# A change to a kernel

A Trainium2 kernel in raw Bass. Each change is traced through the code before it is run; then its result is given, and at the end why.

## The inputs

From the reference program:

~~~python
kernel_name = 'mk_adj_resnorm_d1_adj_r2_44ead8'
_drawn_inputs = setup_inputs
def setup_inputs(seed: int=0):
    np.random.seed(seed)
    _w = jnp.asarray
    def _rec_inputs():
        import jax
        import jax.numpy as jnp
        _gk = jax.random.key(seed)
        x = -1.394e-06 + 0.9999 * jax.random.normal(jax.random.fold_in(_gk, 1), (4096, 256), jnp.float32)
        _a = jax.random.bernoulli(jax.random.fold_in(_gk, 2), 0.000976562, (4096, 4096))
        _a = jnp.logical_or(_a, jnp.swapaxes(_a, -1, -2))
        _a = jnp.logical_or(_a, jnp.eye(4096, dtype=bool))
        adj = _a
        return (x, adj)
    x, adj = _rec_inputs()
    def _L0_gnn_setup():
        import jax, jax.numpy as jnp
        import numpy as np
        import math
        N = 4096
        D_IN = 256
        LOCAL_D = 256
        GLOBAL_D = 256
        key = jax.random.key(seed)
        ks = jax.random.split(key, 16)
        s = 1.0 / math.sqrt(D_IN)
        adj = jax.random.bernoulli(ks[0], 0.01, (N, N))
        adj = adj | jnp.eye(N, dtype=bool)
        return {'adj_matrix': adj, 'x': jax.random.normal(ks[1], (N, D_IN), jnp.float32), 'masked_x': jax.random.normal(ks[2], (N, D_IN), jnp.float32), 'Wlq': jax.random.normal(ks[3], (D_IN, LOCAL_D), jnp.float32) * s, 'Wlk': jax.random.normal(ks[4], (D_IN, LOCAL_D), jnp.float32) * s, 'Wlv': jax.random.normal(ks[5], (D_IN, D_IN), jnp.float32) * s, 'blv': jax.random.normal(ks[6], (D_IN,), jnp.float32) * 0.01, 'Wgq': jax.random.normal(ks[7], (D_IN, GLOBAL_D), jnp.float32) * s, 'Wgk': jax.random.normal(ks[8], (D_IN, GLOBAL_D), jnp.float32) * s, 'Wgv': jax.random.normal(ks[9], (D_IN, D_IN), jnp.float32) * s, 'bgv': jax.random.normal(ks[10], (D_IN,), jnp.float32) * 0.01, 'Wes': jax.random.normal(ks[11], (D_IN, 1), jnp.float32) * s, 'Wev': jax.random.normal(ks[12], (D_IN, D_IN), jnp.float32) * s, 'bev': jax.random.normal(ks[13], (D_IN,), jnp.float32) * 0.01}
    _L0_gnn_all = _L0_gnn_setup()
    _L0_gnn_in = {k: v for k, v in _L0_gnn_all.items() if k in ('masked_x', 'Wlq', 'Wlk', 'Wlv', 'blv', 'Wgq', 'Wgk', 'Wgv', 'bgv', 'Wes', 'Wev', 'bev')}
    del _L0_gnn_all
    return {'x': x, 'adj': adj, 'L0_gnn_masked_x': _L0_gnn_in['masked_x'], 'L0_gnn_Wlq': _L0_gnn_in['Wlq'], 'L0_gnn_Wlk': _L0_gnn_in['Wlk'], 'L0_gnn_Wlv': _L0_gnn_in['Wlv'], 'L0_gnn_blv': _L0_gnn_in['blv'], 'L0_gnn_Wgq': _L0_gnn_in['Wgq'], 'L0_gnn_Wgk': _L0_gnn_in['Wgk'], 'L0_gnn_Wgv': _L0_gnn_in['Wgv'], 'L0_gnn_bgv': _L0_gnn_in['bgv'], 'L0_gnn_Wes': _L0_gnn_in['Wes'], 'L0_gnn_Wev': _L0_gnn_in['Wev'], 'L0_gnn_bev': _L0_gnn_in['bev']}
def setup_inputs(seed=0):
    import zlib
    import numpy as np
    out = dict(_drawn_inputs(seed))
    spreads = {}
    factors = {'L0_gnn_blv': 8.0,
     'L0_gnn_Wgq': 8.0,
     'L0_gnn_Wgk': 8.0,
     'L0_gnn_Wgv': 50.544,
     'L0_gnn_bgv': 64.0,
     'L0_gnn_bev': 64.0}
    for name, (base, spread) in spreads.items():
        noise = np.random.default_rng([zlib.crc32(name.encode()), seed]).standard_normal(out[name].shape)
        drawn = base * np.exp(spread * noise) if base else spread * noise
        out[name] = jnp.asarray(drawn.astype(out[name].dtype))
    for name, factor in factors.items():
        out[name] = (out[name] * factor).astype(out[name].dtype)
    return out
~~~

## The kernel

This version passes the check below. Parts that the changes do not touch are left out, as marked.

~~~python
import concourse.bass as bass
from concourse import mybir
from concourse.alu_op_type import AluOpType as ALU
from contextlib import ExitStack
FP32 = mybir.dt.float32
F32R = mybir.dt.float32r
U8 = mybir.dt.uint8
ACT = mybir.ActivationFunctionType
AX = mybir.AxisListType.X
RMAX = bass.bass_isa.ReduceOp.max
P = 128
N = 4096
D = 256
DC = D // P
KT = N // P
QB = 256
NB = N // QB
QT = QB // P
GK = 4
GW = GK * QB
GB = KT // GK
CG = GB // 2
NG = NB * GB
VW = D + 2
EW = D + 2
# ... lines 26 to 29 left out
LW = 512
NL = N // LW
# ... lines 32 to 34 left out
def started(v):
    return not isinstance(v, int) or v > 0
def held_apart(eng, count, passed):
    if not isinstance(count, int):
        eng.sem_inc(passed, 1)
def build(nc, x, xT, mxT, mx, mask, w, out):
    ctx = ExitStack()
    with ctx:
        def sb(name, shape, dt, to=ctx):
            return to.enter_context(nc.sbuf_tensor(name, shape, dt))
        def pb(name, shape, to=ctx):
# ... lines 46 to 52 stand in the diff
        v_hi = sb("v_hi", [P, KT, VW], F32R)
        v_lo = sb("v_lo", [P, KT, D], F32R)
        g_val = sb("g_val", [P, D], FP32)
        one = sb("one", [P, 4], FP32)
        consts = sb("consts", [P, 4], FP32)
# ... lines 58 to 66 stand in the diff
        wlk = sb("wlkT", [P, DC, D], FP32, own)
        wgq = sb("wgqT", [P, DC, D], FP32, own)
        wgk = sb("wgk", [P, DC, D], FP32, own)
        wgv = sb("wgv", [P, DC, D], FP32, own)
        wlv = sb("wlv", [P, DC, D], FP32, own)
        wlv_hi = sb("wlv_hi", [P, DC, D], F32R, own)
        wlv_lo = sb("wlv_lo", [P, DC, D], F32R, own)
        wev = sb("wev", [P, DC, EW], FP32, own)
        wev_hi = sb("wev_hi", [P, DC, EW], F32R, own)
        wev_lo = sb("wev_lo", [P, DC, EW], F32R, own)
        mm_hi = sb("mm_hi", [P, DC, D], F32R, own)
        mm_lo = sb("mm_lo", [P, DC, D], F32R, own)
        blv = sb("blv", [P, D], FP32, own)
# ... lines 80 to 86 stand in the diff
        x_wide = sb("x_wide", [P, DC, P], FP32, own)
        g_key = sb("g_key", [P, DC], FP32, own)
        m_ps = pb("m_ps", [P, DC, D], own)
        v_ps = pb("v_ps", [P, 2, 2, D], own)
        q_ps = pb("q_ps", [P, DC, LW], own)
        e_ps = pb("e_ps", [P, 2, 512], own)
# ... lines 93 to 99 stand in the diff
        mm_made, mm_hi_done, mm_split = sem("mm_made"), sem("mm_hi_done"), sem("mm_split")
        key_hi, key_lo = sem("key_hi"), sem("key_lo")
        v_made, v_added, v_hi_done, v_lo_done = sem("v_made"), sem("v_added"), sem("v_hi_done"), sem("v_lo_done")
# ... lines 103 to 116 stand in the diff
            body(1, 1)
            with eng.Fori(1, HL) as u:
                body(2 * u, 0)
                body(2 * u + 1, 1)
        def inner(i):
            return not isinstance(i, int) or i >= 0
        block = own.enter_context(nc.Block())
        @block.sync
# ... lines 125 to 154 stand in the diff
            def wide(name):
                return w[name].rearrange("(a n) -> a n", a=1).broadcast_to([P, D])
            act.dma_start(wlv[:], w["Wlv"].rearrange(rows, p=P)).then_inc(wlv_in, 16)
# ... lines 158 to 191 stand in the diff
                act.wait_ge(m_staged[h], 8 * (i - h) + 16)
# ... lines 193 to 249 stand in the diff
            nc.vector.tensor_copy(v_hi[:, :, D:VW], one[:, 0:2].unsqueeze(1).broadcast_to([P, KT, 2])).then_inc(tidy, 1)
            dve.wait_ge(wlv_in, 16)
            dve.wait_ge(wlv_split, 1)
            nc.vector.tensor_tensor(wlv_lo[:], wlv[:], wlv_hi[:], ALU.subtract).then_inc(wlv_split, 1)
            def add_bias(t, n):
                dve.wait_ge(v_made, t + 1)
                if inner(t - VP):
                    dve.wait_ge(v_hi_done, t - VP + 1)
                    dve.wait_ge(v_lo_done, t - VP + 1)
                nc.vector.tensor_tensor(v_raw[:, n], v_ps[:, n], blv[:].unsqueeze(1).broadcast_to([P, 2, D]),
                                        ALU.add).then_inc(v_added, 1)
# ... lines 261 to 281 stand in the diff
            nc.vector.tensor_scalar(x_bar[:], x_bar[:], 1.0 / N, None, ALU.mult).then_inc(mean_made, 1)
            dve.wait_ge(mean_made, 2)
            nc.vector.tensor_copy(x_wide[:], x_bar[:].unsqueeze(2).broadcast_to([P, DC, P])).then_inc(mean_made, 1)
            dve.wait_ge(mm_hi_done, 1)
            nc.vector.scalar_tensor_tensor(mm_lo[:], m_ps[:], SCALE, mm_hi[:], ALU.mult, ALU.subtract).then_inc(mm_split, 1)
# ... lines 287 to 292 left out
            dve.wait_ge(g_score_made, 1)
            dve.wait_ge(self_in, 64)
# ... lines 295 to 318 stand in the diff
                steps = [(c, a, b) for c in range(DC) for a, b in ((hi, rhs_hi), (hi, rhs_lo), (lo, rhs_hi))]
                for n, (c, a, b) in enumerate(steps):
                    last = nc.tensor.matmul(out, a(c), b(c), start=(n == 0), stop=(n == len(steps) - 1))
                return last
            def values(i, n):
                t = VP * i + n
                if n == 0:
                    pe.wait_ge(key_lo, DC * (i + 1))
                if inner(t - 2):
                    pe.wait_ge(v_added, t - 1)
                for k in range(2):
                    at = slice((2 * t + k) * P, (2 * t + k + 1) * P)
# ... lines 331 to 333 left out
            def body(i, h):
                for n in range(VP):
                    values(i, n)
# ... lines 337 to 339 left out
            pe.wait_ge(lqk_in, 32)
# ... lines 341 to 347 left out
            pe.wait_ge(global_in, 64)
# ... lines 349 to 355 left out
            for j in range(DC):
                for c in range(DC):
                    last = nc.tensor.matmul(g_ps[:, 2 + j:3 + j], wgq[:, c, P * j:P * (j + 1)], g_key[:, c:c + 1],
                                            start=(c == 0), stop=(c == DC - 1))
            last.then_inc(g_score_made, 1)
            values(NL - 1, 1)
            pe.wait_ge(mean_made, 3)
            pe.wait_ge(g_score_in, 1)
            for c in range(DC):
                last = nc.tensor.matmul(g_ps[:, 16:16 + D], x_wide[:, c], wgv[:, c], start=(c == 0), stop=(c == DC - 1))
            last.then_inc(g_val_made, 1)
            pe.wait_ge(mm_split, 1)
# ... lines 368 to 376 stand in the diff
            def self_values(i, h, t):
                at = slice(P * t, P * (t + 1))
                if inner(i - 1) or t >= 2:
                    pe.wait_ge(e_done, LT * i + t - 1)
                product(e_ps[:, t % 2, 0:EW], lambda c: m_hi[:, h, c, at], lambda c: m_lo[:, h, c, at],
                        lambda c: wev_hi[:, c], lambda c: wev_lo[:, c]).then_inc(e_made, 1)
            def body(i, h):
                for j in range(DC):
                    queries(i, h, j)
                    if not inner(i - 1) and j == 0:
                        pe.wait_ge(wev_split, 2)
                    for t in range(2 * j, 2 * j + 2):
# ... lines 389 to 394 stand in the diff
    p_hi = sb("p_hi", [P, 2, GW], F32R)
    p_lo = sb("p_lo", [P, 2, GW], F32R)
    top = sb("top", [P, GW], FP32)
# ... lines 398 to 406 stand in the diff
    part_sum = sb("part_sum", [P, QT, 4], FP32)
    prod = sb("prod", [P, QT, 4], FP32)
    denom = sb("denom", [P, QT], FP32)
    rden = sb("rden", [P, QT], FP32)
    share = sb("share", [P, QT, 4], FP32)
    stats = sb("stats", [P, QT, 6], FP32)
    mean_var = sb("mean_var", [P, QT, 2], FP32)
    var_eps = sb("var_eps", [P, QT], FP32)
    rstd = sb("rstd", [P, QT], FP32)
# ... lines 416 to 423 stand in the diff
    exp_done, hi_ready = sem("exp_done"), sem("hi_ready")
    o_taken, part_w_ready, scaled, normed = sem("o_taken"), sem("part_w_ready"), sem("scaled"), sem("normed")
    negmax_steps, share_steps, merged, stat_steps, shift_ready = (
        sem("negmax_steps"), sem("share_steps"), sem("merged"), sem("stat_steps"), sem("shift_ready"))
    sums_ready = sem("sums_ready")
    summed, y_ready, rstd_steps = sem("summed"), sem("y_ready"), sem("rstd_steps")
    sp_passed, dve_passed, pool_passed = sem("sp_passed"), sem("dve_passed"), sem("pool_passed")
    TOPS = 5
    NEG, SHARE, STAT, SUMS = 4, 4, 4, 3
    def bodies(eng, body, first, last, end=NB):
        for b in range(first):
            body(b)
        with eng.Fori(first, end) as b:
            body(b)
        for b in range(end, last + 1):
            body(b)
    def group(b, j):
        g = b * GB + j
        return g if not isinstance(b, int) or 0 <= g < NG else None
    def ending(b, behind):
        return b - behind if not isinstance(b, int) or 0 <= b - behind < NB else None
    rows = "(b t p) d -> b p t d"
    x_rows, mx_rows, out_rows = (a.rearrange(rows, t=QT, p=P) for a in (x, mx, out))
    block = nc.Block()
# ... lines 448 to 454 stand in the diff
                    if started(GB * b + 2 * m - 2):
                        sp.wait_ge(masked, GB * b + 2 * m - 2)
                        held_apart(sp, b, sp_passed)
                    sp.dma_start(mask_in[:, m % 2], mask[b, m]).then_inc(mask_loaded[m % 2], 16)
                if here is not None:
# ... lines 460 to 482 stand in the diff
                        held_apart(sp, b, sp_passed)
                        sp.wait_ge(e_loaded, 16 * one_back)
                    sp.dma_start(e_in[:], e_dram[one_back]).then_inc(e_loaded, 16)
                if here is not None:
                    mask_piece(3)
            bodies(sp, body, 3, NB + 2, NB - 1)
            sp.wait_ge(y_stored, 16 * NB)
        @block.tensor
        def _(pe):
            def scores(b, j):
                g = group(b, j)
# ... lines 494 to 500 stand in the diff
                for k in range(GK):
                    tile = GK * j + k
                    at = slice(P * tile, P * (tile + 1))
                    steps = [(c, a, h) for c in range(DC) for a, h in ((k_hi, 0), (k_hi, 1), (k_lo, 0))]
                    for n, (c, a, h) in enumerate(steps):
                        q = q_in[:, par, h, c] if isinstance(b, int) else q_in[:, bass.ds(par, 1), h, c].squeeze(1)
                        last = nc.tensor.matmul(s_ps[:, j % 2, QB * k:QB * (k + 1)], a[:, c, at], q,
                                                start=(n == 0), stop=(n == len(steps) - 1))
                last.then_inc(scores_ready, 1)
            def weigh(b, j):
                p = group(b, j)
                if p is None:
# ... lines 513 to 522 left out
                for k in range(GK):
                    tile = GK * (j % GB) + k
                    for t in range(QT):
                        o = o_ps[:, par, t]
                        at = slice(QB * k + P * t, QB * k + P * (t + 1))
# ... lines 528 to 533 left out
            def body(b):
                for j in range(GB):
                    scores(b, j)
                    weigh(b, j - LAG_PV)
            bodies(pe, body, 2, NB)
        @block.vector
        def _(dve):
            def shift_scores(b, j):
# ... lines 542 to 548 left out
                nc.vector.tensor_tensor(s, s, m, ALU.subtract).then_inc(shifted, 1)
            def mask_scores(b, j):
# ... lines 551 to 554 left out
                dve.wait_ge(scores_ready, g + 1)
# ... lines 556 to 560 left out
            def running_max(b, j):
                g, at, done = group(b, j), j % CG, TOPS * (2 * b + j // CG)
# ... lines 563 to 570 left out
                else:
                    dve.wait_ge(top_steps, done + at - 1)
                    nc.vector.tensor_tensor(top[:], top[:], ring[:, j], ALU.max).then_inc(top_steps, 1)
            def fold_max(b, j):
                g, at, done = group(b, j), j % CG, TOPS * (2 * b + j // CG)
                if g is not None and at == CG - 1:
# ... lines 577 to 580 left out
                    nc.vector.tensor_tensor(top[:, 0:QB], top[:, 0:QB], top[:, QB:2 * QB], ALU.max).then_inc(top_steps, 1)
            def low_parts(b, j):
# ... lines 583 to 588 left out
                nc.vector.tensor_tensor(p_lo[:, j % 2], ring[:, j % GB], p_hi[:, j % 2], ALU.subtract).then_inc(lo_ready, 1)
            def row_max(e):
                dve.wait_ge(o_taken, 2 * (e + 1))
                dve.wait_ge(e_loaded, 16 * (e + 1))
                if started(e):
                    dve.wait_ge(part_w_ready, QT * e)
                for c in range(2):
                    nc.vector.tensor_copy(tops[:, :, c:c + 1], o_in[:, c, :, D + 2:D + 3]).then_inc(negmax_steps, 1)
# ... lines 597 to 599 left out
            def shares(e):
                dve.wait_ge(part_w_ready, QT * (e + 1))
# ... lines 602 to 604 left out
                nc.vector.tensor_reduce(denom[:], prod[:], AX, ALU.add).then_inc(share_steps, 1)
# ... lines 606 to 608 left out
                if started(e):
                    dve.wait_ge(scaled, 4 * QT * e)
                nc.vector.tensor_tensor(share[:], part_w[:], rden[:].unsqueeze(2).broadcast_to([P, QT, 4]),
# ... lines 612 to 618 stand in the diff
                for t in range(QT):
                    nc.vector.bn_stats(stats[:, t], o_in[:, 1, t, 0:D]).then_inc(stat_steps, 1)
                dve.wait_ge(stat_steps, STAT * e + QT)
                if started(e):
                    dve.wait_ge(rstd_steps, 2 * e)
                    dve.wait_ge(shift_ready, e)
                    held_apart(dve, e, dve_passed)
                for t in range(QT):
                    nc.vector.bn_aggr(mean_var[:, t], stats[:, t]).then_inc(stat_steps, 1)
            def norm_shift(e):
                dve.wait_ge(stat_steps, STAT * (e + 1))
                dve.wait_ge(rstd_steps, 2 * (e + 1))
                if started(e):
                    dve.wait_ge(normed, QT * e)
                nc.vector.scalar_tensor_tensor(shift[:], mean_var[:, :, 0], -1.0, rstd[:], ALU.mult, ALU.mult).then_inc(shift_ready, 1)
            def body(b):
                one_back, two_back = ending(b, 1), ending(b, 2)
                for j in range(GB):
                    mask_scores(b, j)
                    low_parts(b, j - LAG_LOW)
                    running_max(b, j)
                    shift_scores(b, j - LAG_SHIFT)
                    fold_max(b, j)
                    if two_back is not None:
                        if j == 0:
                            shares(two_back)
                        if j == 3:
                            merge(two_back)
                        if j == 4:
                            moments(two_back)
                        if j == 5:
                            norm_shift(two_back)
                    if j == 7 and one_back is not None:
                        row_max(one_back)
# ... lines 653 to 658 stand in the diff
                    return
                act.wait_ge(shifted, p + 1)
                nc.scalar.activation(ring[:, j % GB], ring[:, j % GB], ACT.Exp).then_inc(exp_done, 1)
# ... lines 662 to 664 left out
                nc.scalar.activation(p_hi[:, j % 2], ring[:, j % GB], ACT.Copy).then_inc(hi_ready, 1)
            def take_output(e, c):
                act.wait_ge(pv_done, CG * (2 * e + c + 1))
                if started(e) and c == 0:
                    act.wait_ge(summed, SUMS * e)
                if started(e) and c == 1:
                    act.wait_ge(normed, QT * e)
                nc.scalar.activation(o_in[:, c, :, 0:OW], o_ps[:, c, :, 0:OW], ACT.Copy).then_inc(o_taken, 1)
            def part_weights(e):
# ... lines 674 to 676 left out
                for t in range(QT):
                    nc.scalar.activation(part_w[:, t], tops[:, t], ACT.Exp, bias=neg_max[:, t:t + 1]).then_inc(part_w_ready, 1)
            def scale_parts(e):
                act.wait_ge(share_steps, SHARE * (e + 1))
                if started(e):
# ... lines 682 to 693 stand in the diff
                for j in range(GB):
                    if two_back is not None:
                        if j == 0:
                            part_weights(two_back)
                        if j == 1:
                            scale_parts(two_back)
                        if j == 6:
                            normalise(two_back)
                    if one_back is not None:
                        if j == 5:
# ... lines 704 to 715 stand in the diff
                    return
                pool.wait_ge(lo_ready, p + 1)
                held_apart(pool, p, pool_passed)
                fill(j % GB)
            def all_max(b, j):
                g = group(b, j)
                if g is None:
# ... lines 723 to 725 left out
                if started(chunk - 1):
                    pool.wait_ge(shifted, CG * (chunk - 1))
                    pool.wait_ge(pv_done, CG * (chunk - 2) + 1)
                    held_apart(pool, chunk, pool_passed)
                nc.gpsimd.partition_all_reduce(c_max[:, par], top[:, 0:QB], P, RMAX).then_inc(chunk_max, 1)
            def part_sums(e):
# ... lines 732 to 734 left out
                for c in range(2):
                    nc.gpsimd.tensor_tensor(part_sum[:, :, c:c + 1], o_in[:, c, :, D:D + 1], consts[:, 2:4].unsqueeze(2),
                                            ALU.mult).then_inc(sums_ready, 1)
            def sum_parts(e):
                pool.wait_ge(scaled, 4 * QT * (e + 1))
                nc.gpsimd.tensor_tensor(o_in[:, 1, :, 0:D], o_in[:, 1, :, 0:D], o_in[:, 0, :, 0:D], ALU.add).then_inc(summed, 1)
# ... lines 741 to 750 stand in the diff
                    pool.wait_ge(normed, QT * e)
                    held_apart(pool, e, pool_passed)
                nc.gpsimd.tensor_scalar(var_eps[:], mean_var[:, :, 1], EPS, 1.0, ALU.add, ALU.mult).then_inc(rstd_steps, 1)
                pool.wait_ge(rstd_steps, 2 * e + 1)
# ... lines 755 to 761 stand in the diff
                for j in range(GB):
                    if two_back is not None:
                        if j == 2:
                            sum_parts(two_back)
                        if j == 4:
                            add_x(two_back)
                        if j == 5:
                            inverse_std(two_back)
# ... lines 770 to 778 stand in the diff
    from concourse.bass_utils import run_bass_kernel_spmd
    nc = bacc.Bacc("TRN2", target_bir_lowering=False, num_devices=1)
    arrays = {}
    def given(name, a):
        a = np.ascontiguousarray(a)
        arrays["in_" + name] = a
        return nc.dram_tensor("in_" + name, a.shape, mybir.dt.from_np(a.dtype), kind="ExternalInput").ap()
# ... lines 786 to 788 left out
    mask = adj.T.reshape(GB // 2, 2 * GK, P, NB, QB).transpose(3, 0, 2, 1, 4).reshape(NB, GB // 2, P, 2 * GW)
# ... lines 790 to 799 left out
~~~

## The check

Each version is built for the chip and then run in the instruction-level simulator with its race detector on. The run must end, and the outputs must be finite and agree with the reference within bounds. A version can fail by a data race, a semaphore race, a deadlock, NaN or inf, wrong values, a read of memory that it has not written, or a refusal by the build. The simulator fills memory that was never written with NaN and refuses most reads of bytes that still belong to an earlier tile.

## Change 1, to the kernel above

~~~diff
--- before.py
+++ after.py
@@ -46,7 +46,7 @@
             return to.enter_context(nc.psum_tensor(name, shape, FP32))
         def sem(name):
             return ctx.enter_context(nc.semaphore(name))
-        q_dram = nc.dram_tensor("q_split", (NB, P, 2, DC, QB), FP32, kind="Internal").ap()
+        q_dram = nc.dram_tensor("queries", (NB, P, DC, QB), FP32, kind="Internal").ap()
         e_dram = nc.dram_tensor("self_values", (NB, P, QT, EW), FP32, kind="Internal").ap()
         k_hi = sb("k_hi", [P, DC, N], F32R)
         k_lo = sb("k_lo", [P, DC, N], F32R)
@@ -58,9 +58,10 @@
         prologue(nc, sb, pb, sem, xT, mxT, w, q_dram, e_dram, k_hi, k_lo, v_hi, v_lo, g_val, one, consts)
         attention(nc, sb, pb, sem, x, mx, mask, out, q_dram, e_dram, k_hi, k_lo, v_hi, v_lo, g_val, one, consts)
 def prologue(nc, sb, pb, sem, xT, mxT, w, q_dram, e_dram, k_hi, k_lo, v_hi, v_lo, g_val, one, consts):
+    XS = 4
     own = ExitStack()
     with own:
-        stage = sb("stage", [P, 2, DC, LW], FP32, own)
+        stage = sb("stage", [P, XS, DC, LW], FP32, own)
         m_hi = sb("m_hi", [P, 2, DC, LW], F32R, own)
         m_lo = sb("m_lo", [P, 2, DC, LW], F32R, own)
         wlq = sb("wlqT", [P, DC, D], FP32, own)
@@ -80,7 +81,7 @@
         bev = sb("bev", [P, EW], FP32, own)
         bgv = sb("bgv", [P, D], FP32, own)
         v_raw = sb("v_raw", [P, 2, 2, D], FP32, own)
-        q_out = sb("q_out", [P, 2, DC, LW], F32R, own)
+        q_out = sb("q_out", [P, DC, LW], FP32, own)
         e_out = sb("e_out", [P, LW // P, EW], FP32, own)
         x_sum = sb("x_sum", [P, DC, NL], FP32, own)
         x_bar = sb("x_bar", [P, DC], FP32, own)
@@ -93,7 +94,8 @@
         g_ps = pb("g_ps", [P, 512], own)
         wlv_in, blv_in = sem("wlv_in"), sem("blv_in")
         lqk_in, global_in, self_in = sem("lqk_in"), sem("global_in"), sem("self_in")
-        x_staged = [sem("x_staged_even"), sem("x_staged_odd")]
+        LB = LW // QB
+        x_staged = [sem(f"x_staged_{n}") for n in range(XS)]
         m_staged = [sem("m_staged_even"), sem("m_staged_odd")]
         tidy = sem("tidy")
         wlv_split, wev_split = sem("wlv_split"), sem("wev_split")
@@ -103,14 +105,14 @@
         mean_made, g_key_made, g_key_in, g_score_made = sem("mean_made"), sem("g_key_made"), sem("g_key_in"), sem("g_score_made")
         g_score_in, g_val_made, g_val_done = sem("g_score_in"), sem("g_val_made"), sem("g_val_done")
         m_hi_done, m_lo_done = sem("m_hi_done"), sem("m_lo_done")
-        q_made, q_hi_done, q_lo_done = sem("q_made"), sem("q_hi_done"), sem("q_lo_done")
+        q_made, q_taken = sem("q_made"), sem("q_taken")
         e_made, e_done = sem("e_made"), sem("e_done")
-        q_stored, e_stored = sem("q_stored"), sem("e_stored")
+        q_stored = [sem(f"q_stored_half_{n}") for n in range(DC)]
+        e_stored = [sem(f"e_stored_half_{n}") for n in range(LB)]
         sp_aside = sem("sp_aside")
         VP = LW // P // 2
         VT = KT // 2
         LT = LW // P
-        LB = LW // QB
         HL = NL // 2
         def pieces(eng, body):
             body(0, 0)
@@ -125,30 +127,33 @@
         def _(sp):
             xs = xT.rearrange("(c p) (l n) -> p l c n", p=P, n=LW)
             ms = mxT.rearrange("(c p) (l n) -> p l c n", p=P, n=LW)
-            def load_x(i, h):
-                if inner(i - 2):
-                    sp.wait_ge(key_lo, DC * (i - 1))
-                    held_apart(sp, i, sp_aside)
-                sp.dma_start(stage[:, h], xs[:, bass.ds(i, 1)].squeeze(1)).then_inc(x_staged[h], 16)
-            pieces(sp, load_x)
+            for i in range(NL):
+                if i >= XS:
+                    sp.wait_ge(key_lo, DC * (i - XS + 1))
+                sp.dma_start(stage[:, i % XS], xs[:, i]).then_inc(x_staged[i % XS], 16)
             def load_m(i, h):
                 if inner(i - 2):
-                    sp.wait_ge(m_lo_done, DC * (i - 1))
+                    sp.wait_ge(m_lo_done, i - 1)
                     held_apart(sp, i, sp_aside)
-                    store_q(i - 2)
                 else:
-                    sp.wait_ge(key_lo, DC * (NL + i - 1))
+                    sp.wait_ge(key_lo, DC * (NL - XS + h + 1))
                 sp.dma_start(stage[:, h], ms[:, bass.ds(i, 1)].squeeze(1)).then_inc(m_staged[h], 16)
             def store_q(i):
-                sp.wait_ge(q_lo_done, DC * (i + 1))
-                held_apart(sp, i, sp_aside)
-                for b in range(LB):
-                    sp.dma_start(q_dram[bass.ds(i * LB + b, 1)].rearrange("a p h c n -> p a h c n").squeeze(1),
-                                 q_out[:, :, :, QB * b:QB * (b + 1)].bitcast(FP32)).then_inc(q_stored, 16)
-            pieces(sp, load_m)
+                for c in range(DC):
+                    sp.wait_ge(q_taken, DC * i + c + 1)
+                    held_apart(sp, i, sp_aside)
+                    sp.dma_start(q_dram[bass.ds(LB * i, LB), :, c].rearrange("b p n -> p b n"),
+                                 q_out[:, c].rearrange("p (b n) -> p b n", n=QB)).then_inc(q_stored[c], 16)
+            load_m(0, 0)
+            load_m(1, 1)
+            with sp.Fori(1, HL) as u:
+                for h in range(2):
+                    load_m(2 * u + h, h)
+                    store_q(2 * u - 2 + h)
             for i in range(NL - 2, NL):
                 store_q(i)
-            sp.wait_ge(q_stored, 16 * LB * NL)
+            for c in range(DC):
+                sp.wait_ge(q_stored[c], 16 * NL)
         @block.scalar
         def _(act):
             rows = "(c p) n -> p c n"
@@ -158,34 +163,32 @@
             act.dma_start(blv[:], wide("blv")).then_inc(blv_in, 16)
             act.wait_ge(wlv_in, 16)
             nc.scalar.activation(wlv_hi[:], wlv[:], ACT.Copy).then_inc(wlv_split, 1)
-            def keys_high(i, h):
-                act.wait_ge(x_staged[h], 8 * (i - h) + 16)
+            def keys_high(i):
+                act.wait_ge(x_staged[i % XS], 16 * (i // XS + 1))
                 for c in range(DC):
-                    nc.scalar.activation(k_hi[:, c, bass.ds(LW * i, LW)], stage[:, h, c], ACT.Copy,
-                                         accum_out=x_sum[:, c, bass.ds(i, 1)]).then_inc(key_hi, 1)
+                    nc.scalar.activation(k_hi[:, c, LW * i:LW * (i + 1)], stage[:, i % XS, c], ACT.Copy,
+                                         accum_out=x_sum[:, c, i:i + 1]).then_inc(key_hi, 1)
             def values_high(i):
                 for n in range(VP):
                     t = VP * i + n
                     act.wait_ge(v_added, t + 1)
-                    nc.scalar.activation(v_hi[:, bass.ds(2 * t, 2), 0:D], v_raw[:, n], ACT.Copy).then_inc(v_hi_done, 1)
-            def body(i, h):
-                keys_high(i, h)
-                if inner(i - 1):
+                    nc.scalar.activation(v_hi[:, 2 * t:2 * t + 2, 0:D], v_raw[:, n], ACT.Copy).then_inc(v_hi_done, 1)
+            for i in range(NL):
+                keys_high(i)
+                if i:
                     values_high(i - 1)
-            body(0, 0)
-            for name, to in (("WlqT", wlq), ("WlkT", wlk)):
-                act.dma_start(to[:], w[name].rearrange(rows, p=P)).then_inc(lqk_in, 16)
-            body(1, 1)
-            for name, to in (("Wgk", wgk), ("WgqT", wgq), ("Wgv", wgv)):
-                act.dma_start(to[:], w[name].rearrange(rows, p=P)).then_inc(global_in, 16)
-            act.dma_start(bgv[:], wide("bgv")).then_inc(global_in, 16)
-            act.dma_start(wev[:, :, 0:D], w["Wev"].rearrange(rows, p=P)).then_inc(self_in, 16)
-            act.dma_start(wev[:, 0, D:D + 1], w["Wes"][0:P, :]).then_inc(self_in, 16)
-            act.dma_start(wev[:, 1, D:D + 1], w["Wes"][P:D, :]).then_inc(self_in, 16)
-            act.dma_start(bev[:, 0:D], wide("bev")).then_inc(self_in, 16)
-            with act.Fori(1, HL) as u:
-                body(2 * u, 0)
-                body(2 * u + 1, 1)
+                if i == 1:
+                    for name, to in (("WlqT", wlq), ("WlkT", wlk)):
+                        act.dma_start(to[:], w[name].rearrange(rows, p=P)).then_inc(lqk_in, 16)
+                if i == 2:
+                    for name, to in (("Wgk", wgk), ("WgqT", wgq), ("Wgv", wgv)):
+                        act.dma_start(to[:], w[name].rearrange(rows, p=P)).then_inc(global_in, 16)
+                    act.dma_start(bgv[:], wide("bgv")).then_inc(global_in, 16)
+                if i == 3:
+                    act.dma_start(wev[:, :, 0:D], w["Wev"].rearrange(rows, p=P)).then_inc(self_in, 16)
+                    act.dma_start(wev[:, 0, D:D + 1], w["Wes"][0:P, :]).then_inc(self_in, 16)
+                    act.dma_start(wev[:, 1, D:D + 1], w["Wes"][P:D, :]).then_inc(self_in, 16)
+                    act.dma_start(bev[:, 0:D], wide("bev")).then_inc(self_in, 16)
             act.wait_ge(mm_made, 1)
             nc.scalar.activation(mm_hi[:], m_ps[:], ACT.Copy, scale=SCALE).then_inc(mm_hi_done, 1)
             def rows_high(i, h):
@@ -193,57 +196,46 @@
                 if inner(i - 2):
                     act.wait_ge(e_made, LT * (i - 1))
                 nc.scalar.activation(m_hi[:, h], stage[:, h], ACT.Copy).then_inc(m_hi_done, 1)
-            def queries_high(i, c):
+            def take_queries(i, c):
                 act.wait_ge(q_made, DC * i + c + 1)
-                if inner(i - 1) and c == 0:
-                    act.wait_ge(q_stored, 16 * LB * i)
-                nc.scalar.activation(q_out[:, 0, c], q_ps[:, c], ACT.Copy).then_inc(q_hi_done, 1)
+                if inner(i - 1):
+                    act.wait_ge(q_stored[c], 16 * i)
+                nc.scalar.activation(q_out[:, c], q_ps[:, c], ACT.Copy).then_inc(q_taken, 1)
             rows_high(0, 0)
             values_high(NL - 1)
             act.wait_ge(g_score_in, 1)
             act.wait_ge(self_in, 64)
             nc.scalar.activation(wev_hi[:], wev[:], ACT.Copy).then_inc(wev_split, 1)
             for c in range(DC):
-                queries_high(0, c)
+                take_queries(0, c)
             rows_high(1, 1)
             with act.Fori(1, HL) as u:
                 for h in range(2):
                     i = 2 * u + h
                     for c in range(DC):
-                        queries_high(i - 1, c)
+                        take_queries(i - 1, c)
                         if c == 0:
                             rows_high(i, h)
             for c in range(DC):
-                queries_high(NL - 1, c)
+                take_queries(NL - 1, c)
         @block.gpsimd
         def _(pool):
             nc.gpsimd.memset(one[:], 1.0).then_inc(tidy, 1)
             nc.gpsimd.memset(consts[:, 0:2], -0.5).then_inc(tidy, 1)
             nc.gpsimd.memset(consts[:, 2:4], 1.0).then_inc(tidy, 1)
             nc.gpsimd.memset(bev[:, D:EW], 0.0).then_inc(tidy, 1)
-            def keys_low(i, h):
+            for i in range(NL):
                 for c in range(DC):
                     pool.wait_ge(key_hi, DC * i + c + 1)
-                    at = bass.ds(LW * i, LW)
-                    nc.gpsimd.tensor_tensor(k_lo[:, c, at], stage[:, h, c], k_hi[:, c, at], ALU.subtract).then_inc(key_lo, 1)
-            pieces(pool, keys_low)
-            def rows_low(i, h):
-                pool.wait_ge(m_hi_done, i + 1)
-                if inner(i - 2):
-                    pool.wait_ge(e_made, LT * (i - 1))
-                for c in range(DC):
-                    nc.gpsimd.tensor_tensor(m_lo[:, h, c], stage[:, h, c], m_hi[:, h, c], ALU.subtract).then_inc(m_lo_done, 1)
-            def store_e(i):
-                pool.wait_ge(e_done, LT * (i + 1))
+                    at = slice(LW * i, LW * (i + 1))
+                    nc.gpsimd.tensor_tensor(k_lo[:, c, at], stage[:, i % XS, c], k_hi[:, c, at], ALU.subtract).then_inc(key_lo, 1)
+            def store_e(i, h):
                 for b in range(LB):
-                    pool.dma_start(e_dram[bass.ds(i * LB + b, 1)].squeeze(0), e_out[:, QT * b:QT * (b + 1)]).then_inc(e_stored, 16)
-            def body(i, h):
-                rows_low(i, h)
-                if inner(i - 1):
-                    store_e(i - 1)
-            pieces(pool, body)
-            store_e(NL - 1)
-            pool.wait_ge(e_stored, 16 * LB * NL)
+                    pool.wait_ge(e_done, LT * i + QT * (b + 1))
+                    pool.dma_start(e_dram[bass.ds(i * LB + b, 1)].squeeze(0), e_out[:, QT * b:QT * (b + 1)]).then_inc(e_stored[b], 16)
+            pieces(pool, store_e)
+            for b in range(LB):
+                pool.wait_ge(e_stored[b], 16 * NL)
         @block.vector
         def _(dve):
             dve.wait_ge(tidy, 4)
@@ -261,21 +253,22 @@
             def values_low(t, n):
                 dve.wait_ge(v_added, t + 1)
                 dve.wait_ge(v_hi_done, t + 1)
-                at = bass.ds(2 * t, 2)
+                at = slice(2 * t, 2 * t + 2)
                 nc.vector.tensor_tensor(v_lo[:, at], v_raw[:, n], v_hi[:, at, 0:D], ALU.subtract).then_inc(v_lo_done, 1)
-            def body(i, h):
+            def body(i):
                 for n in range(VP):
                     t = VP * i + n
                     add_bias(t, n)
                     if inner(t - 1):
                         values_low(t - 1, (n - 1) % VP)
+            def rows_low(i, h):
+                dve.wait_ge(m_hi_done, i + 1)
+                if inner(i - 2):
+                    dve.wait_ge(e_made, LT * (i - 1))
+                nc.vector.tensor_tensor(m_lo[:, h], stage[:, h], m_hi[:, h], ALU.subtract).then_inc(m_lo_done, 1)
             dve.wait_ge(blv_in, 16)
-            body(0, 0)
-            body(1, 1)
-            with dve.Fori(1, HL - 1) as u:
-                body(2 * u, 0)
-                body(2 * u + 1, 1)
-            body(NL - 2, 0)
+            for i in range(NL - 1):
+                body(i)
             dve.wait_ge(key_hi, DC * NL)
             nc.vector.tensor_reduce(x_bar[:], x_sum[:], AX, ALU.add).then_inc(mean_made, 1)
             dve.wait_ge(mean_made, 1)
@@ -295,24 +288,26 @@
             nc.vector.tensor_scalar(wev[:, :, D + 1:D + 2], g_ps[:, 2:2 + DC].unsqueeze(2), SCALE, None,
                                     ALU.mult).then_inc(g_score_in, 1)
             values_low(VT - 1, 1)
+            rows_low(0, 0)
             dve.wait_ge(g_val_made, 1)
             dve.wait_ge(global_in, 64)
             nc.vector.tensor_tensor(g_val[:], g_ps[:, 16:16 + D], bgv[:], ALU.add).then_inc(g_val_done, 1)
             dve.wait_ge(wev_split, 1)
             dve.wait_ge(g_score_in, 1)
             nc.vector.tensor_tensor(wev_lo[:], wev[:], wev_hi[:], ALU.subtract).then_inc(wev_split, 1)
-            def body(i, h):
-                for c in range(DC):
-                    dve.wait_ge(q_hi_done, DC * i + c + 1)
-                    if inner(i - 1) and c == 0:
-                        dve.wait_ge(q_stored, 16 * LB * i)
-                    nc.vector.tensor_tensor(q_out[:, 1, c], q_ps[:, c], q_out[:, 0, c], ALU.subtract).then_inc(q_lo_done, 1)
-                    for t in range(2 * c, 2 * c + 2):
-                        dve.wait_ge(e_made, LT * i + t + 1)
-                        if inner(i - 1) and t == 0:
-                            dve.wait_ge(e_stored, 16 * LB * i)
-                        nc.vector.tensor_tensor(e_out[:, t], e_ps[:, t % 2, 0:EW], bev[:], ALU.add).then_inc(e_done, 1)
-            pieces(dve, body)
+            def self_bias(i):
+                for t in range(LT):
+                    dve.wait_ge(e_made, LT * i + t + 1)
+                    if inner(i - 1) and t % QT == 0:
+                        dve.wait_ge(e_stored[t // QT], 16 * i)
+                    nc.vector.tensor_tensor(e_out[:, t], e_ps[:, t % 2, 0:EW], bev[:], ALU.add).then_inc(e_done, 1)
+            rows_low(1, 1)
+            self_bias(0)
+            with dve.Fori(1, HL) as u:
+                for h in range(2):
+                    rows_low(2 * u + h, h)
+                    self_bias(2 * u + h - 1)
+            self_bias(NL - 1)
         @block.tensor
         def _(pe):
             def product(out, hi, lo, rhs_hi, rhs_lo):
@@ -368,9 +363,9 @@
             def queries(i, h, j):
                 if j == 0:
                     pe.wait_ge(m_hi_done, i + 1)
-                    pe.wait_ge(m_lo_done, DC * (i + 1))
+                    pe.wait_ge(m_lo_done, i + 1)
                 if inner(i - 1):
-                    pe.wait_ge(q_lo_done, DC * (i - 1) + j + 1)
+                    pe.wait_ge(q_taken, DC * (i - 1) + j + 1)
                 at = slice(P * j, P * (j + 1))
                 product(q_ps[:, j], lambda c: mm_hi[:, c, at], lambda c: mm_lo[:, c, at],
                         lambda c: m_hi[:, h, c], lambda c: m_lo[:, h, c]).then_inc(q_made, 1)
@@ -389,6 +384,7 @@
                         self_values(i, h, t)
             pieces(pe, body)
 def attention(nc, sb, pb, sem, x, mx, mask, out, q_dram, e_dram, k_hi, k_lo, v_hi, v_lo, g_val, one, consts):
+    q_raw = sb("q_raw", [P, DC, QB], FP32)
     q_in = sb("q_in", [P, 2, 2, DC, QB], F32R)
     ring = sb("ring", [P, GB, GW], FP32)
     mask_in = sb("mask_in", [P, 2, 2 * GW], U8)
@@ -398,9 +394,8 @@
     c_max = sb("c_max", [P, 2, QB], FP32)
     o_in = sb("o_in", [P, 2, QT, OW + 1], FP32)
     e_in = sb("e_in", [P, QT, EW], FP32)
-    x_in = sb("x_in", [P, QT, D], FP32)
     mx_in = sb("mx_in", [P, QT, D], FP32)
-    y_out = sb("y_out", [P, QT, D], FP32)
+    y_rows = sb("y_rows", [P, QT, D], FP32)
     tops = sb("tops", [P, QT, 4], FP32)
     neg_max = sb("neg_max", [P, QT], FP32)
     part_w = sb("part_w", [P, QT, 4], FP32)
@@ -416,8 +411,9 @@
     shift = sb("shift", [P, QT], FP32)
     s_ps = pb("s_ps", [P, 2, GW])
     o_ps = pb("o_ps", [P, 2, QT, 512])
+    q_hi_done, q_split = sem("q_hi_made"), sem("q_split")
     q_loaded, mask_loaded = sem("q_loaded"), [sem("mask_even"), sem("mask_odd")]
-    e_loaded, rows_loaded, y_stored = sem("e_loaded"), sem("rows_loaded"), sem("y_stored")
+    mx_loaded, e_loaded, x_loaded, y_stored = sem("mx_loaded"), sem("e_loaded"), sem("x_loaded"), sem("y_stored")
     scores_ready, pv_done = sem("scores_ready"), sem("pv_done")
     slot_filled, chunk_max = sem("slot_filled"), sem("chunk_max")
     masked, top_steps, shifted, lo_ready = sem("masked"), sem("top_steps"), sem("shifted"), sem("lo_ready")
@@ -448,7 +444,7 @@
     with block:
         @block.sync
         def _(sp):
-            sp.dma_start(q_in[:, 0].bitcast(FP32), q_dram[0]).then_inc(q_loaded, 16)
+            sp.dma_start(q_raw[:], q_dram[0]).then_inc(q_loaded, 16)
             def body(b):
                 here, one_back, two_back, three_back = (ending(b, n) for n in range(4))
                 def mask_piece(m):
@@ -460,23 +456,22 @@
                     mask_piece(0)
                 if three_back is not None:
                     sp.wait_ge(normed, QT * (three_back + 1))
-                    sp.dma_start(out_rows[three_back], y_out[:]).then_inc(y_stored, 16)
+                    sp.dma_start(out_rows[three_back], y_rows[:]).then_inc(y_stored, 16)
                 if here is not None:
                     if not (isinstance(b, int) and b + 1 >= NB):
-                        sp.wait_ge(q_loaded, 16 * (b + 1))
-                        if started(GB * b):
-                            sp.wait_ge(scores_ready, GB * b)
-                        after = b + 1
-                        sp.dma_start(q_in[:, bass.ds(after % 2, 1)].bitcast(FP32),
-                                     q_dram[bass.ds(after, 1)].rearrange("a p h c n -> p a h c n")).then_inc(q_loaded, 16)
+                        sp.wait_ge(q_split, b + 1)
+                        held_apart(sp, b, sp_passed)
+                        sp.dma_start(q_raw[:], q_dram[bass.ds(b + 1, 1)].squeeze(0)).then_inc(q_loaded, 16)
                     mask_piece(1)
                 if two_back is not None:
                     if started(two_back):
-                        sp.wait_ge(y_ready, two_back)
-                    sp.dma_start(x_in[:], x_rows[two_back]).then_inc(rows_loaded, 16)
-                    sp.dma_start(mx_in[:], mx_rows[two_back]).then_inc(rows_loaded, 16)
+                        sp.wait_ge(merged, two_back)
+                    sp.dma_start(mx_in[:], mx_rows[two_back]).then_inc(mx_loaded, 16)
                 if here is not None:
                     mask_piece(2)
+                if two_back is not None:
+                    sp.wait_ge(summed, SUMS * (two_back + 1))
+                    sp.dma_start(y_rows[:], x_rows[two_back]).then_inc(x_loaded, 16)
                 if one_back is not None:
                     if started(one_back):
                         sp.wait_ge(summed, SUMS * one_back)
@@ -494,7 +489,7 @@
                 if g is None:
                     return
                 if j == 0:
-                    pe.wait_ge(q_loaded, 16 * (b + 1))
+                    pe.wait_ge(q_split, b + 1)
                 if started(g - 1):
                     pe.wait_ge(masked, g - 1)
                 par = b % 2
@@ -612,7 +607,7 @@
                                         ALU.mult).then_inc(share_steps, 1)
             def merge(e):
                 dve.wait_ge(summed, SUMS * (e + 1))
-                dve.wait_ge(rows_loaded, 32 * (e + 1))
+                dve.wait_ge(mx_loaded, 16 * (e + 1))
                 nc.vector.tensor_tensor(o_in[:, 1, :, 0:D], o_in[:, 1, :, 0:D], mx_in[:], ALU.max).then_inc(merged, 1)
             def moments(e):
                 dve.wait_ge(y_ready, e + 1)
@@ -653,6 +648,11 @@
             bodies(dve, body, 3, NB + 1)
         @block.scalar
         def _(act):
+            def queries_high(b):
+                act.wait_ge(q_loaded, 16 * (b + 1))
+                if started(GB * (b - 1)):
+                    act.wait_ge(scores_ready, GB * (b - 1))
+                nc.scalar.activation(q_in[:, bass.ds(b % 2, 1), 0].squeeze(1), q_raw[:], ACT.Copy).then_inc(q_hi_done, 1)
             def exponentials(b, j):
                 p = group(b, j)
                 if p is None:
@@ -682,12 +682,12 @@
                     act.wait_ge(y_stored, 16 * e)
                 for t in range(QT):
                     own = (o_in[:, 0, t, 0:D], o_in[:, 1, t, 0:D], e_in[:, t, 0:D])
-                    for n, (part, to) in enumerate([(a, a) for a in own] + [(g_val[:], y_out[:, t])]):
+                    for n, (part, to) in enumerate([(a, a) for a in own] + [(g_val[:], y_rows[:, t])]):
                         nc.scalar.activation(to, part, ACT.Copy, scale=share[:, t, n:n + 1]).then_inc(scaled, 1)
             def normalise(e):
                 act.wait_ge(shift_ready, e + 1)
                 for t in range(QT):
-                    nc.scalar.activation(y_out[:, t], o_in[:, 1, t, 0:D], ACT.Identity, bias=shift[:, t:t + 1],
+                    nc.scalar.activation(y_rows[:, t], o_in[:, 1, t, 0:D], ACT.Identity, bias=shift[:, t:t + 1],
                                          scale=rstd[:, t:t + 1]).then_inc(normed, 1)
             def body(b):
                 one_back, two_back = ending(b, 1), ending(b, 2)
@@ -704,12 +704,21 @@
                             take_output(one_back, 0)
                         if j == 7:
                             take_output(one_back, 1)
+                    if j == 2 and ending(b, -1) is not None:
+                        queries_high(b + 1)
                     exponentials(b, j - LAG_SHIFT)
-            bodies(act, body, 3, NB + 1)
+            queries_high(0)
+            bodies(act, body, 3, NB + 1, NB - 1)
         @block.gpsimd
         def _(pool):
             def fill(slot):
                 nc.gpsimd.memset(ring[:, slot], MASKED).then_inc(slot_filled, 1)
+            def queries_low(b):
+                pool.wait_ge(q_hi_done, b + 1)
+                if started(GB * (b - 1)):
+                    pool.wait_ge(scores_ready, GB * (b - 1))
+                q = q_in[:, bass.ds(b % 2, 1)].squeeze(1)
+                nc.gpsimd.tensor_tensor(q[:, 1], q_raw[:], q[:, 0], ALU.subtract).then_inc(q_split, 1)
             def refill(b, j):
                 p = group(b, j)
                 if p is None or (isinstance(b, int) and p + GB >= NG):
@@ -741,10 +750,11 @@
                 pool.wait_ge(summed, SUMS * e + 1)
                 nc.gpsimd.tensor_tensor(o_in[:, 1, :, 0:D], o_in[:, 1, :, 0:D], e_in[:, :, 0:D], ALU.add).then_inc(summed, 1)
                 pool.wait_ge(summed, SUMS * e + 2)
-                nc.gpsimd.tensor_tensor(o_in[:, 1, :, 0:D], o_in[:, 1, :, 0:D], y_out[:], ALU.add).then_inc(summed, 1)
+                nc.gpsimd.tensor_tensor(o_in[:, 1, :, 0:D], o_in[:, 1, :, 0:D], y_rows[:], ALU.add).then_inc(summed, 1)
             def add_x(e):
                 pool.wait_ge(merged, e + 1)
-                nc.gpsimd.tensor_tensor(o_in[:, 1, :, 0:D], o_in[:, 1, :, 0:D], x_in[:], ALU.add).then_inc(y_ready, 1)
+                pool.wait_ge(x_loaded, 16 * (e + 1))
+                nc.gpsimd.tensor_tensor(o_in[:, 1, :, 0:D], o_in[:, 1, :, 0:D], y_rows[:], ALU.add).then_inc(y_ready, 1)
             def inverse_std(e):
                 pool.wait_ge(stat_steps, STAT * (e + 1))
                 if started(e):
@@ -755,7 +765,9 @@
                 nc.gpsimd.tensor_tensor(rstd[:], var_eps[:], consts[:, 0:2], ALU.pow).then_inc(rstd_steps, 1)
             nc.gpsimd.memset(part_sum[:], 1.0).then_inc(pool_passed, 1)
             pool.wait_ge(pool_passed, 1)
-            for slot in range(GB):
+            fill(0)
+            queries_low(0)
+            for slot in range(1, GB):
                 fill(slot)
             def body(b):
                 one_back, two_back = ending(b, 1), ending(b, 2)
@@ -770,9 +782,11 @@
                     refill(b, j - LAG_LOW)
                     if j % CG == CG - 1:
                         all_max(b, j)
+                    if j == 3 and ending(b, -1) is not None:
+                        queries_low(b + 1)
                     if j == 7 and one_back is not None:
                         part_sums(one_back)
-            bodies(pool, body, 3, NB + 1)
+            bodies(pool, body, 3, NB + 1, NB - 1)
 def kernel(**inputs):
     import numpy as np
     import concourse.bacc as bacc
~~~

### Trace

1. The hunks, in order.
- `q_dram` becomes `(NB, P, DC, QB)` unsplit.
- `stage` grows to XS=4 slots. `q_out` shrinks to `[P, DC, LW]` FP32.
- Semaphores: four `x_staged`, `q_taken`, `q_stored[c]`, `e_stored[b]`.
- SP: unrolled x loads, new `load_m` thresholds, per-half `store_q`.
- ACT: unrolled keys and values, `take_queries`. Pool: unrolled `k_lo`, `store_e` only. DVE: `rows_low`, `self_bias`. PE: `m_lo_done`, `q_taken` waits.
- Attention: `q_raw` added, `x_in` removed, `y_out` becomes `y_rows` and also holds x. `rows_loaded` splits into `mx_loaded` and `x_loaded`. `queries_high` on ACT and `queries_low` on Pool; both loops end at NB-1.

2. Does prologue SBUF fit? Persistent bytes: k_hi and k_lo 65536, v_hi 33024, v_lo 32768, g_val 1024, one and consts 32; sum 132384. Prologue: stage 16384, m_hi and m_lo 16384, six plain weights 12288, wlv splits 4096, three wev arrays 6192, mm splits 4096, blv+bev+bgv 3080, v_raw 4096, q_out 4096, e_out 4128, small ones 1104; sum 75944. The total is 208328. The Trainium skill's SBUF page gives about 208 KiB usable, so about 4,500 bytes remain.

3. Does attention SBUF fit? With o_in last dim 260 (`OW + 1`, from `D + 2:D + 3` being the last of the OW columns): q_raw 2048, q_in 8192, ring 32768, mask_in 4096, p_hi and p_lo 16384, top 4096, c_max 2048, o_in 4160, e_in 2064, mx_in 2048, y_rows 2048, small about 272. Sum 80224, total 212608, just below the limit.

4. x staging. Load i=4 goes to slot 0 after `key_lo >= 2`: Pool has finished piece 0, itself behind `key_hi`, so both readers are done. `keys_high(4)` waits `x_staged[0] >= 32`. Load 7 waits key_lo 8, piece 3, slot 3. Each semaphore has one load in flight.

5. Can the m loads overwrite x pieces still in use? `load_m(0,0)` waits `DC * (8-4+0+1)` = 10: piece 4, the last in slot 0. `load_m(1,1)` waits 12: piece 5, the last in slot 1. Pieces 6 and 7 use slots 2 and 3. `load_m(2)` waits `m_lo_done >= 1`, one increment per piece now, behind `m_hi_done`. `load_m(7)` waits 6, piece 5. The thresholds match.

6. The reused m buffers. `rows_low(i)` waits `e_made >= 4(i-1)`, the last self-value matmul of piece i-2, which PE starts after its query matmuls; the tensor page states that matmuls complete in program order. `rows_high(2)` overwrites `m_hi[0]`, also read by `rows_low(0)`: load_m(2) waited for m_lo_done 1 before `m_staged` could reach 32. Closed.

7. Query output. `take_queries(1,0)` waits q_made 3 and `q_stored[0] >= 16`; store_q(0) issues c=0 after q_taken 1, c=1 after 2. PE `queries(1,0)` waits q_taken 1 before reusing that bank. At i=7 the stores wait 15 and 16, and the final waits ask 128 on each half. Source `[P, 2, 256]` meets destination `b p n -> p b n`, also `[P, 2, 256]`. Each half has its own semaphore, as the DMA page asks for transfers in flight together.

8. Is there a cycle among ACT, DVE, PE and SP? DVE `rows_low(1,1)` needs rows_high(1), which follows take_queries(0,1), needing q_made 2. PE reaches `queries(0,1)` after self values t=0,1, which at i=0 have no e_done wait. Its t=2 waits e_done 1, which self_bias(0) gives after rows_low(1). Middle trip: PE (2,t=2) waits e_done 9 from self_bias(2), behind rows_low(3), behind rows_high(3), which waits take_queries(2,0) at q_made 5 and e_made 8; PE has passed both. load_m(4) follows store_q(1), at q_taken 4, and feeds rows_high(4) later. No cycle.

9. Early order. `rows_low(0,0)` waits rows_high(0,0), which ACT issues before values_high(7), so values_low(15) and it both resolve. The weight loads move behind values_high(0) or later. PE lines 337-339 and 341-347 are left out, so the exact place of the lqk wait among them is unseen; the printed `pe.wait_ge(lqk_in, 32)` stands after the values `body`.

10. Self values. Pool waits e_done 4i+2 for b=0 and 4i+4 for b=1. DVE at t=0 waits `e_stored[0] >= 16i`, at t=2 `e_stored[1] >= 16i`. The final waits are 128 each, and e_out halves correspond to t//2.

11. Splitting queries in attention. SP loads q_raw with block 0; `queries_high(0)` waits 16 and `started(-8)` is false. `queries_low(0)` waits q_hi_done 1 and increments q_split; PE block 0 waits 1. SP reloads q_raw after `q_split >= b + 1`, so both readers are done. For block 2, slot 0 is overwritten only at `scores_ready >= 8`, all of block 0; block 15 waits 112, through block 13. ACT and Pool loops run b=3..14, so b+1 reaches 15; static b=15 gives `ending(15,-1)` None. The operands are `[P, DC, QB]` in SBUF, legal for ACT and Pool.

12. Does the new handshake block? Pool (b,3) waits ACT (b,2), which needs SP's load in body b, behind q_split b+1 from Pool (b-1,3), and scores_ready 8b. Pool issues all_max(b,3) before queries_low, so the DVE shifts are not starved. The LAG constants are left out. SP needs `normed` from ACT body b-1 before it; nothing points forward.

13. y_rows carries three meanings. ACT writes the scaled g_val after `y_stored >= 16e`. Pool reads it in the third sum; SP waits `summed >= 3(e+1)` and loads x. Pool add_x waits `x_loaded >= 16(e+1)` and merged. ACT normalise waits shift_ready e+1, which lies behind moments and y_ready, so that read has ended. SP then stores after normed. For e=0: summed 3, x_loaded 16, y_ready 1, shift_ready 1, y_stored 16 before scale_parts(1). At e=15 the values are 48 and 256.

14. Could SP's new summed wait starve masks? It sits before mask_piece(3), needed by DVE only at j=6. summed comes from Pool (b,2), fed by ACT (b,1) and DVE (b,0), which need only piece 0. DVE merge(b,3) and moments(b,4) need mx and x, neither behind piece 3. Closed. mx_in reload waits `merged >= two_back`, its only reader.

15. Static b=15 on Pool. refill now skips p>=120. Initial 8 fills plus 120 refills give 128, enough for 128 groups. The skipped ones served no group.

16. `held_apart` is not used in queries_low, queries_high or add_x, each with two register waits. The printed take_output and norm_shift also put several register waits before an instruction; the need on Pool is not shown, and stays a small doubt.

17. Weighing: no fault is found. The riskiest new access is x loaded into y_rows, ordered by `sp.wait_ge(summed, SUMS * (two_back + 1))` before it and `x_loaded` then shift_ready after it. The small SBUF margin does not change. The forecast is a pass.

Verdict before the run: it passes the check (chance of passing: 85 in 100).

### Result

The version passed the check.

## Why change 1 passed

A near version failed with a semaphore race:

~~~text
SemaphoreRace: Activation (I-254) waits for semaphore $136 q_stored >= 16, which can be met by SP (I-96) (incremented it to 16) and also by SP (I-105) (incremented it to 32): on hardware the wait may pass after either.
~~~

From that version to this one (the hunks that bear on the fault; one other is left out):

~~~diff
--- before.py
+++ after.py
@@ -107,10 +108,10 @@
         q_made, q_taken = sem("q_made"), sem("q_taken")
         e_made, e_done = sem("e_made"), sem("e_done")
-        q_stored, e_stored = sem("q_stored"), sem("e_stored")
+        q_stored = [sem(f"q_stored_half_{n}") for n in range(DC)]
+        e_stored = [sem(f"e_stored_half_{n}") for n in range(LB)]
         sp_aside = sem("sp_aside")
         VP = LW // P // 2
         VT = KT // 2
         LT = LW // P
-        LB = LW // QB
         HL = NL // 2
         def pieces(eng, body):
@@ -143,5 +144,5 @@
                     held_apart(sp, i, sp_aside)
                     sp.dma_start(q_dram[bass.ds(LB * i, LB), :, c].rearrange("b p n -> p b n"),
-                                 q_out[:, c].rearrange("p (b n) -> p b n", n=QB)).then_inc(q_stored, 16)
+                                 q_out[:, c].rearrange("p (b n) -> p b n", n=QB)).then_inc(q_stored[c], 16)
             load_m(0, 0)
             load_m(1, 1)
@@ -152,5 +153,6 @@
             for i in range(NL - 2, NL):
                 store_q(i)
-            sp.wait_ge(q_stored, 16 * DC * NL)
+            for c in range(DC):
+                sp.wait_ge(q_stored[c], 16 * NL)
         @block.scalar
         def _(act):
@@ -198,5 +200,5 @@
                 act.wait_ge(q_made, DC * i + c + 1)
                 if inner(i - 1):
-                    act.wait_ge(q_stored, 16 * (DC * (i - 1) + c + 1))
+                    act.wait_ge(q_stored[c], 16 * i)
                 nc.scalar.activation(q_out[:, c], q_ps[:, c], ACT.Copy).then_inc(q_taken, 1)
             rows_high(0, 0)
@@ -231,7 +233,8 @@
                 for b in range(LB):
                     pool.wait_ge(e_done, LT * i + QT * (b + 1))
-                    pool.dma_start(e_dram[bass.ds(i * LB + b, 1)].squeeze(0), e_out[:, QT * b:QT * (b + 1)]).then_inc(e_stored, 16)
+                    pool.dma_start(e_dram[bass.ds(i * LB + b, 1)].squeeze(0), e_out[:, QT * b:QT * (b + 1)]).then_inc(e_stored[b], 16)
             pieces(pool, store_e)
-            pool.wait_ge(e_stored, 16 * LB * NL)
+            for b in range(LB):
+                pool.wait_ge(e_stored[b], 16 * NL)
         @block.vector
         def _(dve):
@@ -297,5 +300,5 @@
                     dve.wait_ge(e_made, LT * i + t + 1)
                     if inner(i - 1) and t % QT == 0:
-                        dve.wait_ge(e_stored, 16 * (LB * (i - 1) + t // QT + 1))
+                        dve.wait_ge(e_stored[t // QT], 16 * i)
                     nc.vector.tensor_tensor(e_out[:, t], e_ps[:, t % 2, 0:EW], bev[:], ALU.add).then_inc(e_done, 1)
             rows_low(1, 1)
~~~

The easiest place to break is the reuse of `q_out`. `store_q` issues two DMAs per piece, one per half, and the second need not wait for the first to land. `act.wait_ge(q_stored[c], 16 * i)` names only the half about to be overwritten. The next store of half c waits for `q_taken`, which comes after this wait. So at most one store is in flight per semaphore when the count is read.

In the near version both halves raised one `q_stored`, and ACT waited for `16 * (DC * (i - 1) + c + 1)`, which is 16 for i=1, c=0. The message says that SP I-96 or SP I-105 can meet that wait. Only `store_q` raises `q_stored`, and its first two increments, to 16 and to 32, are the stores of half 0 and half 1 of piece 0. The rule is in the message, and the Trainium skill's page on DMA bandwidth and descriptors agrees: two DMAs in flight on one semaphore can fill the count before the first has landed. ACT could then overwrite `q_out[:, 0]` while its store still reads it.

`e_stored[b]` with `dve.wait_ge(e_stored[t // QT], 16 * i)` removes the same pattern for `e_out`; that fault alone was not run. The new reuse of `y_rows` holds by `summed`, `x_loaded`, `shift_ready` and `y_stored`.

The trace in hindsight. The forecast was right. Step 7 holds the deciding point: it noted that each half has its own semaphore and cited the DMA page for transfers in flight together. Step 10 traced the waits on `e_stored` half by half, without naming that reason. Step 17 called the reuse of `y_rows` the riskiest access, while the near version failed at `q_stored`. Recounted: SBUF totals 208328 and 212608 bytes, thresholds 10 and 12 for the m loads, final waits of 128, and `scores_ready` 112 for block 15. Step 3 inferred the width of `o_in`, step 9 stopped at the left-out `lqk_in` neighbourhood, and step 12 reasoned without the LAG constants. The pass settles, for this checker, the space doubt, the order in which the weights are loaded, and step 16's doubt about the missing `held_apart`. It settles nothing about the chip.

To carry over. When a store is split into several DMAs whose buffers are released separately, check that each buffer's release wait reads a semaphore that no other DMA in flight can raise, unless the wait counts that DMA's whole increment too, or that increment is ordered after the wait or after the increments that the wait counts; otherwise a running count on one shared semaphore does not show which DMA landed.
